# A change to a kernel

A Trainium2 kernel in raw Bass for eight cores. Each change is traced through the code before it is run; then its result is given, and at the end why.

## The inputs

From the reference program:

~~~python
kernel_name = 'mk_seq_postln_d1_jaxref_2048_e5bb43'
def setup_inputs(seed: int = 0):
    np.random.seed(seed)
    _w = jnp.asarray
    def _L0_attn_setup():
        import jax, jax.numpy as jnp
        import numpy as np
        H, KVH, DH = (16, 4, 128)
        EPS = 1e-08
        def _rmsnorm(t, gamma):
            ms = jnp.mean(t * t, axis=-1, keepdims=True)
            return t * jax.lax.rsqrt(ms + EPS) * gamma
        key = jax.random.key(seed)
        ks = jax.random.split(key, 5)
        d = H * DH
        kv_d = KVH * DH
        x = jax.random.normal(ks[0], (2, 2048, d), dtype=jnp.float32)
        Wq = jax.random.normal(ks[1], (d, d), dtype=jnp.float32) * d ** (-0.5)
        Wk = jax.random.normal(ks[2], (d, kv_d), dtype=jnp.float32) * d ** (-0.5)
        Wv = jax.random.normal(ks[3], (d, kv_d), dtype=jnp.float32) * d ** (-0.5)
        Wo = jax.random.normal(ks[4], (d, d), dtype=jnp.float32) * d ** (-0.5)
        q_gamma = jnp.ones((DH,), dtype=jnp.float32)
        k_gamma = jnp.ones((DH,), dtype=jnp.float32)
        return {'x': x, 'Wq': Wq, 'Wk': Wk, 'Wv': Wv, 'Wo': Wo, 'q_gamma': q_gamma, 'k_gamma': k_gamma}
    _L0_attn_in = _L0_attn_setup()
    def _L0_ffn_setup():
        import jax, jax.numpy as jnp
        import numpy as np
        DIM_IN = 2048
        DIM_HIDDEN = 8192
        key = jax.random.key(seed)
        k_x, k_g, k_u, k_d = jax.random.split(key, 4)
        s_in = 1.0 / np.sqrt(DIM_IN)
        s_hid = 1.0 / np.sqrt(DIM_HIDDEN)
        x = jax.random.normal(k_x, (4, 2048, DIM_IN), dtype=jnp.float32)
        w_gate = jax.random.uniform(k_g, (DIM_HIDDEN, DIM_IN), jnp.float32, -s_in, s_in)
        w_up = jax.random.uniform(k_u, (DIM_HIDDEN, DIM_IN), jnp.float32, -s_in, s_in)
        w_down = jax.random.uniform(k_d, (DIM_IN, DIM_HIDDEN), jnp.float32, -s_hid, s_hid)
        return {'x': x, 'w_gate': w_gate, 'w_up': w_up, 'w_down': w_down}
    _L0_ffn_in = _L0_ffn_setup()
    _d = {
        "L0_attn_x": _L0_attn_in["x"],
        "L0_attn_Wq": _L0_attn_in["Wq"],
        "L0_attn_Wk": _L0_attn_in["Wk"],
        "L0_attn_Wv": _L0_attn_in["Wv"],
        "L0_attn_Wo": _L0_attn_in["Wo"],
        "L0_attn_q_gamma": _L0_attn_in["q_gamma"],
        "L0_attn_k_gamma": _L0_attn_in["k_gamma"],
        "L0_ffn_w_gate": _L0_ffn_in["w_gate"],
        "L0_ffn_w_up": _L0_ffn_in["w_up"],
        "L0_ffn_w_down": _L0_ffn_in["w_down"],
    }
    _x0 = _d["L0_attn_x"]
    _d["L0_attn_x"] = jax.random.normal(jax.random.fold_in(jax.random.key(seed), 1), (2, 4096, 2048), dtype=_x0.dtype)
    del _x0
    return _d
~~~

## The kernel

This version passes the check below.

~~~python
import numpy as np
from contextlib import ExitStack
import concourse.bass as bass
import concourse.mybir as mybir
from concourse.bass_utils import run_bass_kernel_spmd
F32 = mybir.dt.float32
F16 = mybir.dt.float16
BF16 = mybir.dt.bfloat16
AX = mybir.AxisListType.X
OP = mybir.AluOpType
ACT = mybir.ActivationFunctionType
B, S, D = 2, 4096, 2048
H, KVH, DH = 16, 4, 128
HID = 8192
NT = 8
NKT = S // 128
NH = NT * H
EPS_RMS = 1e-8
EPS_LN = 1e-5
BIG = 3.0e38
PRING = 12288
TRING = 16384
def item(i):
    hg, s = i // 32, i // 4 % 8
    return hg, s, 7 - s, 4 * hg + i % 4
CH = []
NCH = []
for _i in range(NH):
    _nb = item(_i)[2] + 1
    _kb, _c = 0, 0
    while _kb < _nb:
        _w = 1 if (_nb - _kb) % 2 else 2
        CH.append((_i, _c, _kb, _w))
        _kb += _w
        _c += 1
    NCH.append(_c)
NC = len(CH)
LASTC = [max(n for n in range(NC) if CH[n][0] == i) for i in range(NH)]
MORE = [sum(NCH[j] > 2 for j in range(i + 1)) for i in range(NH)]
PTC = [sum(NCH[j] for j in range(i % 4, i + 1, 4)) for i in range(NH)]
MANY = [sum(NCH[j] > 1 for j in range(i + 1)) for i in range(NH)]
QN = 384
QD = []
_blk = 0
for _n in range(NC):
    _blk += CH[_n][3]
    _prev = QD[-1] if QD else 0
    QD.append(min(QN, int(QN * _blk / (576 * 0.96)), _prev // 16 * 16 + 16))
TM = []
for _n in range(NC):
    _q = QD[_n] - (QD[_n - 1] if _n else 0)
    _w = CH[_n][3]
    TM.append((TM[-1] if TM else 0.0) + (_w * 0.432 + 0.884 * _q if QD[_n] < QN else _w * 0.9))
def upto(times):
    return [sum(t <= TM[n] for t in times) for n in range(NC)]
def span(table, n):
    return range(table[n - 1] if n else 0, table[n])
def when_q(m):
    return TM[min(n for n in range(NC) if QD[n] >= m)]
TEND = [TM[LASTC[i]] for i in range(NH)]
NORM = upto([t + 4.0 for t in TEND])
PV0 = [0]
PVT = []
for _p in range(NH // 2):
    _k = 4 * (item(2 * _p)[2] + 1)
    _len = TEND[2 * _p + 1] - (TEND[2 * _p - 1] if _p else 0.0)
    for _j in range(_k):
        _t = TEND[2 * _p + 1] + (18.0 if _p < 52 else 13.0) + 0.6 * _len * _j / _k
        PVT.append(max(_t, PVT[-1] + (1.5 if _j == 0 else 0.0) if PVT else 0.0))
    PV0.append(PV0[-1] + _k)
VD = upto(PVT)
ZEV = [sum(PV0[p + 1] <= v for p in range(NH // 2)) for v in VD]
QEV = upto([when_q(16 * (u + 1)) for u in range(24)])
XLD = upto([when_q(16 * (u + 1)) + 0.3 for u in range(24)])
_qn = []
for _u in range(24):
    for _j in range(6):
        _qn.append(max(when_q(16 * (_u + 1)) + 5.0 + 1.2 * _j, _qn[-1] if _qn else 0.0))
QNORM = upto(_qn)
QSQ = upto([when_q(16 * (u + 1)) + 2.5 for u in range(24)])
QTR = upto([_qn[6 * u + 5] + 1.0 for u in range(24)])
WPLACE = [0, 1, 2, 3, 4, 0, 1, 2, 3, 5, 6, 4, 0, 1, 2, 3]
WNTH = [WPLACE[:k + 1].count(WPLACE[k]) for k in range(16)]
WFREE = {11: 29, 12: 30, 13: 31, 14: 32, 15: 61}
WQL = upto([60.0, TEND[31] + 20.0, TEND[31] + 50.0, when_q(4 * WFREE[11]) + 0.3,
            TEND[63] + 20.0, TEND[63] + 45.0, TEND[63] + 70.0, when_q(4 * WFREE[15]) + 0.3])
_t3 = TEND[95]
WOL = upto([_t3 + 16.0 + 12.0 * k for k in range(8)])
WOC = upto([_t3 + 16.0 + 12.0 * (k // 4) + 9.0 + 0.8 * (k % 4) for k in range(32)])
FLD = upto([when_q(QN) + 0.3 + 8.0 * k for k in range(5)])
def ring(sizes, cap):
    offs, olds, cur = [], [], 0
    for k, w in enumerate(sizes):
        if cur + w > cap:
            cur = 0
        old = [j for j in range(max(0, k - 40), k)
               if offs[j] < cur + w and cur < offs[j] + sizes[j]]
        live = []
        for j in old:
            if not any(offs[m] < offs[j] + sizes[j] and offs[j] < offs[m] + sizes[m]
                       and offs[m] <= max(offs[j], cur) and
                       offs[m] + sizes[m] >= min(offs[j] + sizes[j], cur + w)
                       for m in range(j + 1, k)):
                live.append(j)
        offs.append(cur)
        olds.append(live)
        cur += w
    return offs, olds
POFF, POLD = ring([512 * (item(i)[2] + 1) for i in range(NH)], PRING)
TOFF, TOLD = ring([1024 * (item(2 * p)[2] + 1) for p in range(NH // 2)], TRING)
def build_program():
    nc = bass.Bass("TRN2", target_bir_lowering=False,
                   dynamic_dma_scratch_size=2048)
    def inp(name, shape):
        return nc.dram_tensor(name, shape, F32, kind="ExternalInput").ap()
    xkv_d = inp("xkv", [8, 4, 128, 4, 512])
    xa_d = inp("xa", [8, 128, 2, 1024])
    xt_d = inp("xt", [NT, 128, 16, 128])
    xq_d = inp("xq", [NT, 128, D])
    wq_d = inp("wq", [16, 128, 4, 512])
    wkv_d = inp("wkv", [8, 128, 2, 1024])
    wo_d = inp("wo", [2, 8, 128, 2, 1024])
    wg_d = inp("wg", [64, 128, 16, 128])
    wu_d = inp("wu", [64, 128, 16, 128])
    wd_d = inp("wd", [64, 128, 4, 512])
    gq_d = inp("gq", [128, DH])
    gk_d = inp("gk", [128, DH])
    mask_d = inp("mask", [128, 512])
    eye_d = nc.inline_tensor(np.eye(128, dtype=np.float32), "eye").ap()
    out_d = nc.dram_tensor("out", [NT * 128, D], F32, kind="ExternalOutput").ap()
    TE, VE, SE, SY, GP = nc.tensor, nc.vector, nc.scalar, nc.sync, nc.gpsimd
    AT_C = 2176
    AT_QZ = AT_C + 3072
    AT_KV = AT_QZ + 32768
    AT_WQ = AT_KV + 65536
    AT_P = AT_WQ + 40960
    AT_XT = AT_P + 24576
    AT_PT = AT_XT + 16384
    AT_EX = AT_PT + 32768
    def at(name, shape, dtype, offset):
        return nc.alloc_sbuf_tensor_at(name, shape, dtype, offset=offset)
    gq = at("gq_s", [128, DH], F32, AT_C)
    gk = at("gk_s", [128, DH], F32, AT_C + 512)
    half = at("half", [128, 4], F32, AT_C + 1024)
    one = at("one", [128, 4], F32, AT_C + 1056)
    mx = at("mx", [128, 8, 4], F32, AT_C + 1088)
    el = at("el", [128, 8, 4], F32, AT_C + 1216)
    ww = at("ww", [128, 8, 4], F32, AT_C + 1344)
    jw = at("jw", [128, 8, 4], F32, AT_C + 1472)
    mm = at("mm", [128, 8], F32, AT_C + 1600)
    ll = at("ll", [128, 8], F32, AT_C + 1632)
    rl = at("rl", [128, 8], F32, AT_C + 1664)
    qs = at("qs", [128, 2, 4], F32, AT_C + 1696)
    qe = at("qe", [128, 2, 4], F32, AT_C + 1728)
    qr = at("qr", [128, 2, 4], F32, AT_C + 1760)
    ks = at("ks", [128, 2, 4], F32, AT_C + 2304)
    ke = at("ke", [128, 2, 4], F32, AT_C + 2336)
    kr = at("kr", [128, 2, 4], F32, AT_C + 2368)
    sa = at("sa", [128, 8, 2], F32, AT_C + 2400)
    sm = at("sm", [128, 8], F32, AT_C + 2464)
    nm = at("nm", [128, 8], F32, AT_C + 2496)
    sv = at("sv", [128, 8], F32, AT_C + 2528)
    se = at("se", [128, 8], F32, AT_C + 2560)
    rs = at("rs", [128, 8], F32, AT_C + 2592)
    sb = at("sb", [128, 8, 4], F32, AT_C + 2624)
    sc = at("sc", [128, 8, 2], F32, AT_C + 2752)
    qz = at("qz", [128, H, 1024], F16, AT_QZ)
    kv = at("kv", [128, KVH, 8192], F16, AT_KV)
    wqr = [at(f"wqr{i}", [128, 4, 512], F32, AT_WQ + 8192 * i if i < 5 else
              AT_KV + 8192 * (i - 5)) for i in range(7)]
    mask32 = at("mask32", [128, 512], F32, AT_EX)
    mask = at("mask_s", [128, 512], BF16, AT_EX + 2048)
    idm32 = at("idm32", [128, 128], F32, AT_EX + 3072)
    idm = at("idm", [128, 128], BF16, AT_EX + 3584)
    q16 = [at(f"q16_{i}", [128, 512], F16, AT_EX + 8192 + 1024 * i) for i in range(2)]
    def sem(name):
        return nc.alloc_semaphore(name)
    d_gam = sem("d_gam")
    d_mask = sem("d_mask")
    s_mask = sem("s_mask")
    s_one = sem("s_one")
    s_half = sem("s_half")
    s_gneg = sem("s_gneg")
    d_wq = [sem(f"d_wq{i}") for i in range(7)]
    d_qt = [sem(f"d_qt{i}") for i in range(2)]
    d_kt = [sem(f"d_kt{i}") for i in range(2)]
    d_xt = [sem(f"d_xt{i}") for i in range(2)]
    s_vev = sem("s_vev")
    s_qn = sem("s_qn")
    s_qsq = sem("s_qsq")
    s_qeps = sem("s_qeps")
    s_qr = sem("s_qr")
    s_qsc = sem("s_qsc")
    def square_q(u, src):
        p = u % 2
        if u >= 2:
            SE.wait_ge(d_qt[p], 16 * (u // 2))
            SE.wait_ge(s_qeps, u - 1)
        for j in range(4):
            sq = SE.activation(q16[p][:, 128 * j:128 * (j + 1)],
                               src[:, 128 * j:128 * (j + 1)], ACT.Square,
                               accum_out=qs[:, p, j:j + 1])
        sq.then_inc(s_qsq, 1)
    def normalise_q(j, u, src):
        p = u % 2
        if j == 0:
            GP.wait_ge(s_qsq, u + 1)
            GP.tensor_scalar(qe[:, p, :], qs[:, p, :], 1.0, DH * EPS_RMS,
                             OP.mult, OP.add).then_inc(s_qeps, 1)
            GP.wait_ge(s_qeps, u + 1)
            GP.tensor_tensor(qr[:, p, :], qe[:, p, :], half[:], op=OP.pow).then_inc(s_qr, 1)
        elif j < 5:
            if j == 1:
                GP.wait_ge(s_qr, u + 1)
            h = j - 1
            GP.tensor_scalar(src[:, 128 * h:128 * (h + 1)], src[:, 128 * h:128 * (h + 1)],
                             qr[:, p, h:h + 1], None, OP.mult).then_inc(s_qsc, 1)
        else:
            GP.wait_ge(s_qsc, 4 * u + 4)
            GP.tensor_tensor(q16[p][:].rearrange("p (a b) -> p a b", a=4),
                             src[:].rearrange("p (a b) -> p a b", a=4),
                             gq[:].unsqueeze(1).broadcast_to([128, 4, DH]),
                             op=OP.mult).then_inc(s_qn, 1)
    def transpose_q(u, hg, s):
        SY.wait_ge(s_qn, u + 1)
        SY.dma_start_transpose(qz[:, 4 * hg:4 * hg + 4, 128 * s:128 * (s + 1)],
                               q16[u % 2][:]).then_inc(d_qt[u % 2], 16)
    xs = [at(f"xs{i}", [128, 2, 1024], F32, (AT_XT if i < 2 else AT_P) + 8192 * (i % 2))
          for i in range(4)]
    x16 = [at(f"x16_{i}", [128, 16, 512], F16, AT_XT if i == 0 else AT_P) for i in range(2)]
    wkv = at("wkv_s", [128, 16, 1024], F16, AT_PT)
    stg = [at(f"stg{i}", [128, 2048], F32, AT_QZ + 8192 + 8192 * i) for i in range(3)]
    q32a = [at(f"q32a{i}", [128, 512], F32,
               (AT_WQ + 3 * 8192 if i < 4 else AT_P + 16384) + 2048 * (i % 4)) for i in range(8)]
    sqk = at("sqk", [128, 512], F32, AT_EX + 4096)
    k16 = [at(f"k16_{i}", [128, 512], F16, AT_EX + 6144 + 1024 * i) for i in range(2)]
    psa = nc.psum_tensor("psa", [128, 8, 512], F32)
    pa = psa.__enter__()
    d_a0 = [sem(f"d_a0_{i}") for i in range(2)]
    d_xa = [sem(f"d_xa{i}") for i in range(4)]
    d_stg = [sem(f"d_stg{i}") for i in range(3)]
    s_wkvc = sem("s_wkvc")
    s_xc = sem("s_xc")
    s_qa = sem("s_qa")
    s_qaev = sem("s_qaev")
    s_qaes = sem("s_qaes")
    s_kvmm = sem("s_kvmm")
    s_ksq = sem("s_ksq")
    s_kred = sem("s_kred")
    s_keps = sem("s_keps")
    s_kr = sem("s_kr")
    s_kn = sem("s_kn")
    def load_stage(m):
        if m >= 3:
            k = m - 3
            if k < 8:
                SE.wait_ge(s_wkvc, k + 1)
            else:
                SE.wait_ge(s_xc, k - 7)
        if m < 8:
            SE.dma_start(stg[m % 3][:], wkv_d[m].rearrange("p a b -> p (a b)")
                         ).then_inc(d_stg[m % 3], 16)
        else:
            SE.dma_start(stg[m % 3][:],
                         xkv_d[(m - 8) // 4, (m - 8) % 4].rearrange("p a b -> p (a b)")
                         ).then_inc(d_stg[m % 3], 16)
    def cast_x(k):
        kb, c = k // 4, k % 4
        VE.wait_ge(d_stg[(k + 8) % 3], 16 * ((k + 8) // 3 + 1))
        if kb < 2 and c == 0:
            VE.wait_ge(s_qa, 6 if kb == 0 else 8)
        if kb >= 2 and c == 0:
            VE.wait_ge(s_kvmm, 4 * (kb - 1))
        VE.tensor_copy(x16[kb % 2][:, 4 * c:4 * c + 4, :],
                       stg[(k + 8) % 3][:]).then_inc(s_xc, 1)
    def front_sync():
        for dc in range(2):
            SY.dma_start(wqr[0][:, dc, :], wq_d[0, :, dc, :]).then_inc(d_a0[dc], 16)
            SY.dma_start(xs[0][:, dc, :], xa_d[0, :, dc, :]).then_inc(d_a0[dc], 16)
        SY.dma_start(wqr[0][:, 2:4, :], wq_d[0, :, 2:4, :]).then_inc(d_wq[0], 16)
        SY.dma_start(xs[1][:], xa_d[1]).then_inc(d_xa[1], 16)
        SY.dma_start(gq[:], gq_d).then_inc(d_gam, 16)
        SY.dma_start(gk[:], gk_d).then_inc(d_gam, 16)
        for b in range(2, 8):
            if b % 2 == 0:
                SY.dma_start(wqr[b // 2][:], wq_d[b // 2]).then_inc(d_wq[b // 2], 16)
            if b >= 4:
                SY.wait_ge(s_qa, b - 3)
            SY.dma_start(xs[b % 4][:], xa_d[b]).then_inc(d_xa[b % 4], 16)
        SY.dma_start(mask32[:], mask_d).then_inc(d_mask, 16)
        SY.dma_start(idm32[:], eye_d).then_inc(d_mask, 16)
        for kt in range(NKT):
            SY.wait_ge(s_kn, kt + 1)
            SY.dma_start_transpose(kv[:, :, 128 * kt:128 * (kt + 1)],
                                   k16[kt % 2][:]).then_inc(d_kt[kt % 2], 16)
            if kt < 8:
                transpose_q(kt, 0, kt)
    def front_scalar():
        SE.wait_ge(d_a0[1], 32)
        for m in range(3):
            load_stage(m)
        for m in range(8):
            SE.wait_ge(d_stg[m % 3], 16 * (m // 3 + 1))
            SE.copy(wkv[:, 2 * m:2 * m + 2, :], stg[m % 3][:]).then_inc(s_wkvc, 1)
            load_stage(m + 3)
        for m in range(11, 15):
            load_stage(m)
        SE.wait_ge(s_qa, 8)
        for j in range(4, 8):
            SE.copy(q32a[j][:], pa[:, j, :]).then_inc(s_qaes, 1)
        for kt in range(NKT):
            SE.wait_ge(s_kvmm, kt + 1)
            if kt >= 1:
                SE.wait_ge(s_kred, kt)
            SE.activation(sqk[:], pa[:, 2 * (kt % 4), :], ACT.Square).then_inc(s_ksq, 1)
            SE.copy(kv[:, :, 4096 + 128 * kt:4096 + 128 * (kt + 1)],
                    pa[:, 2 * (kt % 4) + 1, :]).then_inc(s_vev, 1)
            if kt < 8:
                if kt < 4:
                    SE.wait_ge(s_qaev, kt + 1)
                else:
                    SE.wait_ge(s_qaes, kt - 3)
                square_q(kt, q32a[kt])
            if 15 + kt < 40:
                load_stage(15 + kt)
            if kt in (9, 13, 17, 21):
                b = 4 + (kt - 9) // 4
                SE.dma_start(wqr[WPLACE[b]][:], wq_d[b]).then_inc(d_wq[WPLACE[b]], 16)
            if kt in (28, 29):
                SE.dma_start(xt[kt - 28][:], xt_d[kt - 28]).then_inc(d_xt[kt - 28], 16)
    def front_vector():
        VE.memset(half[:], -0.5).then_inc(s_half, 1)
        VE.memset(one[:], -1.0).then_inc(s_one, 1)
        VE.wait_ge(d_gam, 32)
        VE.tensor_scalar(gq[:], gq[:], -1.0, None, op0=OP.mult).then_inc(s_gneg, 1)
        for k in range(4):
            cast_x(k)
        VE.wait_ge(d_mask, 32)
        VE.tensor_copy(mask[:], mask32[:])
        VE.tensor_copy(idm[:], idm32[:]).then_inc(s_mask, 1)
        VE.wait_ge(s_qa, 8)
        for j in range(4):
            VE.tensor_copy(q32a[j][:], pa[:, j, :]).then_inc(s_qaev, 1)
        for kt in range(NKT):
            if 4 + kt < 32:
                cast_x(4 + kt)
            p = kt % 2
            VE.wait_ge(s_ksq, kt + 1)
            VE.tensor_reduce(ks[:, p, :], sqk[:].rearrange("p (a b) -> p a b", a=4),
                             axis=AX, op=OP.add).then_inc(s_kred, 1)
            VE.wait_ge(s_kr, kt + 1)
            if kt >= 2:
                VE.wait_ge(d_kt[p], 16 * (kt // 2))
            for h in range(4):
                ap = VE.scalar_tensor_tensor(k16[p][:, 128 * h:128 * (h + 1)],
                                             pa[:, 2 * (kt % 4), 128 * h:128 * (h + 1)],
                                             kr[:, p, h:h + 1], gk[:],
                                             op0=OP.mult, op1=OP.mult)
            ap.then_inc(s_kn, 1)
    def front_gpsimd():
        GP.wait_ge(s_half, 1)
        GP.wait_ge(s_one, 1)
        GP.wait_ge(s_gneg, 1)
        for kt in range(NKT):
            p = kt % 2
            GP.wait_ge(s_kred, kt + 1)
            GP.tensor_scalar(ke[:, p, :], ks[:, p, :], 1.0 / DH, EPS_RMS,
                             OP.mult, OP.add).then_inc(s_keps, 1)
            GP.wait_ge(s_keps, kt + 1)
            GP.tensor_tensor(kr[:, p, :], ke[:, p, :], half[:], op=OP.pow).then_inc(s_kr, 1)
            if kt < 8:
                for j in range(6):
                    normalise_q(j, kt, q32a[kt])
    def front_tensor():
        for dc in range(16):
            b = dc // 2
            if dc < 2:
                TE.wait_ge(d_a0[dc], 32)
            if dc == 2:
                TE.wait_ge(d_wq[0], 16)
            if dc >= 4 and dc % 4 == 0:
                TE.wait_ge(d_wq[dc // 4], 16)
            if dc >= 2 and dc % 2 == 0:
                TE.wait_ge(d_xa[b % 4], 16 * (b // 4 + (0 if b == 4 else 1)))
            for s in range(NT):
                mq = TE.matmul(pa[:, s, :], xs[b % 4][:, dc % 2, 128 * s:128 * (s + 1)],
                               wqr[dc // 4][:, dc % 4, :], start=(dc == 0), stop=(dc == 15))
            if dc % 2 == 1:
                mq.then_inc(s_qa, 1)
        for kt in range(NKT):
            kb, j, o = kt // 4, kt % 4, 2 * (kt % 4)
            if j == 0:
                TE.wait_ge(s_xc, 4 * (kb + 1))
            if kt == 0:
                TE.wait_ge(s_wkvc, 8)
                TE.wait_ge(s_qaev, 2)
            if kt == 1:
                TE.wait_ge(s_qaev, 4)
            if kt == 2:
                TE.wait_ge(s_qaes, 2)
            if kt == 3:
                TE.wait_ge(s_qaes, 4)
            if kt >= 4:
                TE.wait_ge(s_kn, kt - 3)
                TE.wait_ge(s_vev, kt - 3)
            for dc in range(16):
                TE.matmul(pa[:, o, :], x16[kb % 2][:, dc, 128 * j:128 * (j + 1)],
                          wkv[:, dc, 0:512], start=(dc == 0), stop=(dc == 15))
                mk = TE.matmul(pa[:, o + 1, :], x16[kb % 2][:, dc, 128 * j:128 * (j + 1)],
                               wkv[:, dc, 512:1024], start=(dc == 0), stop=(dc == 15))
            mk.then_inc(s_kvmm, 1)
    xt = [at(f"xt{i}", [128, 16, 128], F32, AT_XT + 8192 * i) for i in range(2)]
    front_sync()
    front_scalar()
    front_vector()
    front_gpsimd()
    front_tensor()
    psa.__exit__(None, None, None)
    pr = at("pr", [128, PRING], F16, AT_P)
    pt = at("pt", [128, TRING], F16, AT_PT)
    q32 = [at(f"q32_{i}", [128, 512], F32, AT_EX + 4096 + 2048 * i) for i in range(2)]
    f = at("f", [128, NT, D], F32, AT_WQ)
    woa = at("woa", [128, 16, 1024], F16, AT_KV)
    wob = at("wob", [128, 16, 1024], F16, AT_KV + 32768)
    wst = [at(f"wst{i}", [128, 2048], F32, AT_KV + 32768 + 8192 * i) for i in range(2)]
    ctx_c = ExitStack()
    pss = [ctx_c.enter_context(nc.psum_tensor(f"pss{i}", [128, 1024], F32)) for i in range(3)]
    psv = ctx_c.enter_context(nc.psum_tensor("psv", [128, 512], F32))
    psq = ctx_c.enter_context(nc.psum_tensor("psq", [128, 512], F32))
    d_pt = [sem(f"d_pt{i}") for i in range(4)]
    d_wst = [sem(f"d_wst{i}") for i in range(2)]
    d_f = [sem(f"d_f{i}") for i in range(8)]
    s_sc = sem("s_sc")
    s_min = sem("s_min")
    s_mm = sem("s_mm")
    s_exp = sem("s_exp")
    s_ww = sem("s_ww")
    s_ll = sem("s_ll")
    s_jw = sem("s_jw")
    s_jv = sem("s_jv")
    s_rl = sem("s_rl")
    s_nrm = sem("s_nrm")
    s_pv = sem("s_pv")
    s_zev = sem("s_zev")
    s_qb = sem("s_qb")
    s_qe = sem("s_qe")
    s_woa = sem("s_woa")
    def q_matmul(m):
        u, dc = m // 16, m % 16
        idx = 4 * (1 + u // 8) + dc // 4
        if dc == 0:
            TE.wait_ge(d_xt[u % 2], 16 * (u // 2 + 1))
            if u == 0:
                TE.wait_ge(s_kn, NKT)
                TE.wait_ge(s_vev, NKT)
            if u > 0:
                TE.wait_ge(s_qe, u)
        if dc % 4 == 0 and u % 8 == 0:
            TE.wait_ge(d_wq[WPLACE[idx]], 16 * WNTH[idx])
        mq = TE.matmul(psq[:], xt[u % 2][:, dc, :], wqr[WPLACE[idx]][:, dc % 4, :],
                       start=(dc == 0), stop=(dc == 15))
        if dc % 4 == 3:
            mq.then_inc(s_qb, 1)
    def v_matmul(v):
        p = max(q for q in range(NH // 2) if PV0[q] <= v)
        kt = v - PV0[p]
        hg, s, g, _ = item(2 * p)
        if kt == 0:
            TE.wait_ge(d_pt[2 * p % 4], 16 * PTC[2 * p])
            TE.wait_ge(d_pt[(2 * p + 1) % 4], 16 * PTC[2 * p + 1])
            if p > 0:
                TE.wait_ge(s_zev, p)
            else:
                TE.wait_ge(s_vev, NKT)
        mv = TE.matmul(psv[:, 0:256], kv[:, hg, 4096 + 128 * kt:4096 + 128 * (kt + 1)],
                       pt[:, TOFF[p] + 256 * kt:TOFF[p] + 256 * (kt + 1)],
                       start=(kt == 0), stop=(kt == 4 * g + 3))
        if kt == 4 * g + 3:
            mv.then_inc(s_pv, 1)
    def joint_tensor():
        TE.wait_ge(s_mask, 1)
        for n in range(NC):
            i, c, kb, nb = CH[n]
            hg, s, g, h = item(i)
            if n < 3:
                TE.wait_ge(s_kn, NKT - 3 + n)
                TE.wait_ge(s_vev, NKT - 3 + n)
            if n == 3:
                TE.wait_ge(s_kn, NKT)
                TE.wait_ge(s_vev, NKT)
            if n >= 3:
                TE.wait_ge(s_exp, n - 2)
            if i == 0:
                TE.wait_ge(d_kt[0], 32 * (kb + nb))
                TE.wait_ge(d_kt[1], 32 * (kb + nb))
            if c == 0 and i % 4 == 0:
                TE.wait_ge(d_qt[i // 4 % 2], 16 * (i // 8 + 1))
            for j in range(nb):
                diagonal = kb + j == g
                ms = TE.matmul(pss[n % 3][:, 512 * j:512 * (j + 1)],
                               qz[:, h, 128 * s:128 * (s + 1)],
                               kv[:, hg, 512 * (kb + j):512 * (kb + j + 1)],
                               start=True, stop=not diagonal)
                if diagonal:
                    ms = TE.matmul(pss[n % 3][:, 512 * j:512 * (j + 1)], idm[:], mask[:],
                                   start=False, stop=True)
            ms.then_inc(s_sc, 1)
            for v in span(VD, n):
                v_matmul(v)
            for m in span(QD, n):
                q_matmul(m)
        for v in range(VD[-1], PV0[-1]):
            v_matmul(v)
    def normalise_p(i):
        g = item(i)[2]
        VE.wait_ge(s_rl, i + 1)
        o = POFF[i]
        for n in range(LASTC[i] - NCH[i] + 1, LASTC[i] + 1):
            _, c, kb, nb = CH[n]
            sl = pr[:, o + 512 * kb:o + 512 * (kb + nb)]
            if NCH[i] > 1:
                VE.tensor_scalar(sl, sl, ww[:, i % 8, c:c + 1], rl[:, i % 8:i % 8 + 1],
                                 op0=OP.mult, op1=OP.mult).then_inc(s_nrm, 1)
            else:
                VE.tensor_scalar(sl, sl, rl[:, i % 8:i % 8 + 1], None,
                                 op0=OP.mult).then_inc(s_nrm, 1)
    def values_out(p):
        hg, s, g, h = item(2 * p)
        SE.wait_ge(s_pv, p + 1)
        SE.copy(qz[:, h:h + 2, 128 * s:128 * (s + 1)], psv[:, 0:256]).then_inc(s_zev, 1)
    def joint_vector():
        for n in range(NC):
            i, c, kb, nb = CH[n]
            k = i % 8
            last = c == NCH[i] - 1
            VE.wait_ge(s_sc, n + 1)
            VE.tensor_reduce(mx[:, k, c:c + 1], pss[n % 3][:, 0:512 * nb],
                             axis=AX, op=OP.min).then_inc(s_min, 1)
            if last:
                if c > 0:
                    VE.wait_ge(s_min, n + 1)
                    VE.tensor_reduce(mm[:, k:k + 1], mx[:, k, 0:c + 1],
                                     axis=AX, op=OP.min).then_inc(s_mm, 1)
            for j in span(NORM, n):
                normalise_p(j)
        for j in range(NORM[-1], NH):
            normalise_p(j)
    def joint_scalar():
        for n in range(NC):
            i, c, kb, nb = CH[n]
            k = i % 8
            for p in span(ZEV, n):
                values_out(p)
            for u in span(QEV, n):
                SE.wait_ge(s_qb, 4 * (u + 1))
                if u >= 2:
                    SE.wait_ge(s_qn, 8 + u - 1)
                SE.copy(q32[u % 2][:], psq[:]).then_inc(s_qe, 1)
            if c == 0:
                for j in POLD[i]:
                    SE.wait_ge(d_pt[j % 4], 16 * PTC[j])
            SE.wait_ge(s_min, n + 1)
            SE.activation(pr[:, POFF[i] + 512 * kb:POFF[i] + 512 * (kb + nb)],
                          pss[n % 3][:, 0:512 * nb], ACT.Exp, bias=mx[:, k, c:c + 1],
                          scale=-1.0, accum_out=el[:, k, c:c + 1]).then_inc(s_exp, 1)
            if c > 0 and c == NCH[i] - 1:
                SE.wait_ge(s_mm, MANY[i])
                SE.activation(ww[:, k, 0:c + 1], mx[:, k, 0:c + 1], ACT.Exp,
                              bias=mm[:, k:k + 1], scale=-1.0).then_inc(s_ww, 1)
            for u in span(QSQ, n):
                SE.wait_ge(s_qe, u + 1)
                square_q(8 + u, q32[u % 2])
            for u in span(XLD, n):
                if u + 2 < 24:
                    SE.dma_start(xt[u % 2][:], xt_d[(u + 2) % 8]).then_inc(d_xt[u % 2], 16)
            for w in span(WQL, n):
                idx = 8 + w
                if idx == 10:
                    SE.wait_ge(s_pv, 16)
                if idx > 10:
                    SE.wait_ge(s_qb, WFREE[idx])
                SE.dma_start(wqr[WPLACE[idx]][:], wq_d[idx]).then_inc(d_wq[WPLACE[idx]], 16)
            for w in span(WOL, n):
                if w >= 2:
                    SE.wait_ge(s_woa, 4 * (w - 1))
                if w == 1:
                    SE.wait_ge(s_pv, 48)
                SE.dma_start(wst[w % 2][:], wo_d[0, w].rearrange("p a b -> p (a b)")
                             ).then_inc(d_wst[w % 2], 16)
            for s in span(FLD, n):
                if s == 0:
                    SE.wait_ge(s_qb, 96)
                SE.dma_start(f[:, s, :], xq_d[s]).then_inc(d_f[s], 16)
        for s in range(FLD[-1], 5):
            SE.dma_start(f[:, s, :], xq_d[s]).then_inc(d_f[s], 16)
        for p in range(ZEV[-1], NH // 2):
            values_out(p)
    def joint_gpsimd():
        for n in range(NC):
            i, c, kb, nb = CH[n]
            k = i % 8
            if c == NCH[i] - 1:
                if c > 0:
                    GP.wait_ge(s_ww, MANY[i])
                    GP.tensor_tensor(jw[:, k, 0:c + 1], ww[:, k, 0:c + 1], el[:, k, 0:c + 1],
                                     op=OP.mult).then_inc(s_jw, 1)
                    GP.wait_ge(s_jw, MANY[i])
                    if c == 3:
                        GP.tensor_tensor(jw[:, k, 0:2], jw[:, k, 0:2], jw[:, k, 2:4],
                                         op=OP.add).then_inc(s_jv, 1)
                    if c == 2:
                        GP.tensor_tensor(jw[:, k, 0:1], jw[:, k, 0:1], jw[:, k, 2:3],
                                         op=OP.add).then_inc(s_jv, 1)
                    if c >= 2:
                        GP.wait_ge(s_jv, MORE[i])
                    GP.tensor_tensor(ll[:, k:k + 1], jw[:, k, 0:1], jw[:, k, 1:2],
                                     op=OP.add).then_inc(s_ll, 1)
                    GP.wait_ge(s_ll, MANY[i])
                    GP.tensor_tensor(rl[:, k:k + 1], ll[:, k:k + 1], one[:, 0:1],
                                     op=OP.pow).then_inc(s_rl, 1)
                else:
                    GP.wait_ge(s_exp, n + 1)
                    GP.tensor_tensor(rl[:, k:k + 1], el[:, k, 0:1], one[:, 0:1],
                                     op=OP.pow).then_inc(s_rl, 1)
            for m in span(QNORM, n):
                normalise_q(m % 6, 8 + m // 6, q32[m // 6 % 2])
            for m in span(WOC, n):
                w, j = m // 4, m % 4
                if j == 0:
                    GP.wait_ge(d_wst[w % 2], 16 * (w // 2 + 1))
                GP.tensor_copy(woa[:, 2 * w + j // 2, 512 * (j % 2):512 * (j % 2 + 1)],
                               wst[w % 2][:, 512 * j:512 * (j + 1)]).then_inc(s_woa, 1)
    def transpose_p(i):
        p = i // 2
        g = item(i)[2]
        if i % 2 == 0 and TOLD[p]:
            SY.wait_ge(s_pv, max(TOLD[p]) + 1)
        if i >= 4:
            SY.wait_ge(d_pt[i % 4], 16 * PTC[i - 4])
        dst = pt[:, TOFF[p]:TOFF[p] + 1024 * (g + 1)].rearrange(
            "p (k h q) -> p k h q", h=2, q=128)
        for n in range(LASTC[i] - NCH[i] + 1, LASTC[i] + 1):
            _, c, kb, nb = CH[n]
            SY.wait_ge(s_nrm, n + 1)
            SY.dma_start_transpose(dst[:, 4 * kb:4 * (kb + nb), i % 2, :],
                                   pr[:, POFF[i] + 512 * kb:POFF[i] + 512 * (kb + nb)]
                                   ).then_inc(d_pt[i % 4], 16)
    def joint_sync():
        SY.wait_ge(s_vev, NKT)
        for n in range(NC):
            for i in span(NORM, n):
                transpose_p(i)
            for u in span(QTR, n):
                transpose_q(8 + u, 1 + u // 8, u % 8)
        for i in range(NORM[-1], NH):
            transpose_p(i)
    joint_sync()
    joint_scalar()
    joint_vector()
    joint_gpsimd()
    joint_tensor()
    ctx_c.close()
    yT = at("yT", [128, 16, 1024], F16, AT_PT)
    ost = [at(f"ost{i}", [128, 2048], F32, AT_PT + 8192 * i) for i in range(4)]
    y16 = [at(f"y16_{i}", [128, D], F16, AT_EX + 4096 * i) for i in range(2)]
    fst = [at(f"fst{i}", [128, 2048], F32, AT_KV + 8192 * i) for i in range(4)]
    wg16 = [at(f"wg16_{i}", [128, 16, 128], F16, AT_XT + 8192 * i) for i in range(2)]
    wu16 = [at(f"wu16_{i}", [128, 16, 128], F16, AT_XT + 8192 * i + 4096) for i in range(2)]
    ctx_d = ExitStack()
    pso = [ctx_d.enter_context(nc.psum_tensor(f"pso{i}", [128, 1024], F32)) for i in range(4)]
    d_ost = [sem(f"d_ost{i}") for i in range(4)]
    d_yt = [sem(f"d_yt{i}") for i in range(2)]
    d_fst = [sem(f"d_fst{i}") for i in range(4)]
    s_wob = sem("s_wob")
    s_o = sem("s_o")
    s_or = sem("s_or")
    s_sum = sem("s_sum")
    s_nm = sem("s_nm")
    s_var = sem("s_var")
    s_veps = sem("s_veps")
    s_rs = sem("s_rs")
    s_y = sem("s_y")
    s_y16 = sem("s_y16")
    s_wc = sem("s_wc")
    s_wdc = sem("s_wdc")
    def place_gu(n, up):
        return (2 * n if n < 2 else 3 * n - 1) + up
    def place_d(q):
        return 3 * q + 4 if q < 62 else 190 + q - 62
    ORDER = {}
    for _m in range(64):
        ORDER[place_gu(_m, 0)] = (wg_d, _m)
        ORDER[place_gu(_m, 1)] = (wu_d, _m)
        ORDER[place_d(_m)] = (wd_d, _m)
    def load_ffn(k):
        if k >= 4:
            kind, m = ORDER[k - 4]
            if kind is wd_d:
                SY.wait_ge(s_wdc, m + 1)
            else:
                SY.wait_ge(s_wc, 2 * m + (2 if kind is wu_d else 1))
        kind, m = ORDER[k]
        SY.dma_start(fst[k % 4][:], kind[m].rearrange("p a b -> p (a b)")
                     ).then_inc(d_fst[k % 4], 16)
    def cast_gu(n):
        if n >= 2:
            SE.wait_ge(s_up, n - 1)
        for up in range(2):
            k = place_gu(n, up)
            SE.wait_ge(d_fst[k % 4], 16 * (k // 4 + 1))
            SE.copy((wu16 if up else wg16)[n % 2][:], fst[k % 4][:]).then_inc(s_wc, 1)
    def out_sync():
        SY.wait_ge(s_pv, 64)
        for b in range(4):
            SY.dma_start(ost[b][:], wo_d[1, b].rearrange("p a b -> p (a b)")
                         ).then_inc(d_ost[b], 16)
        for j in range(4):
            SY.wait_ge(d_pt[j], 16 * PTC[NH - 4 + j])
        for s in range(5, 8):
            SY.dma_start(f[:, s, :], xq_d[s]).then_inc(d_f[s], 16)
        for b in range(4, 8):
            SY.wait_ge(s_wob, b - 3)
            SY.dma_start(ost[b % 4][:], wo_d[1, b].rearrange("p a b -> p (a b)")
                         ).then_inc(d_ost[b % 4], 16)
        SY.wait_ge(s_o, 8)
        for k in range(4):
            load_ffn(k)
        SY.wait_ge(s_wob, 8)
        for s in range(NT):
            SY.wait_ge(s_y16, s + 1)
            SY.dma_start_transpose(yT[:, :, 128 * s:128 * (s + 1)],
                                   y16[s % 2][:]).then_inc(d_yt[s % 2], 16)
            if s >= 4:
                load_ffn(s)
    def out_tensor():
        TE.wait_ge(s_woa, 32)
        for s in range(NT):
            TE.wait_ge(s_zev, 2 * (24 + s) + 2)
            if s == 0:
                TE.wait_ge(s_exp, NC)
            if s == 3:
                TE.wait_ge(s_zev, 64)
            if s >= 4:
                TE.wait_ge(s_or, s - 3)
            for h in range(H):
                for j in range(2):
                    mo = TE.matmul(pso[s % 4][:, 512 * j:512 * (j + 1)],
                                   qz[:, h, 128 * s:128 * (s + 1)],
                                   woa[:, h, 512 * j:512 * (j + 1)],
                                   start=(h == 0), stop=(h == H - 1))
            mo.then_inc(s_o, 1)
        TE.wait_ge(s_wob, 8)
        for s in range(NT):
            TE.wait_ge(s_or, 8 + s - 3)
            for h in range(H):
                for j in range(2):
                    mo = TE.matmul(pso[s % 4][:, 512 * j:512 * (j + 1)],
                                   qz[:, h, 128 * s:128 * (s + 1)],
                                   wob[:, h, 512 * j:512 * (j + 1)],
                                   start=(h == 0), stop=(h == H - 1))
            mo.then_inc(s_o, 1)
    def out_vector():
        for a in range(2):
            for s in range(NT):
                sl = f[:, s, 1024 * a:1024 * (a + 1)]
                VE.wait_ge(s_o, 8 * a + s + 1)
                if a == 0:
                    VE.wait_ge(d_f[s], 16)
                VE.scalar_tensor_tensor(sl, sl, 2.0, pso[s % 4][:], op0=OP.mult, op1=OP.add,
                                        accum_out=sa[:, s, a:a + 1]).then_inc(s_or, 1)
                if a == 1:
                    VE.wait_ge(s_rs, s + 1)
                    VE.tensor_scalar(f[:, s, :], f[:, s, :], nm[:, s:s + 1], rs[:, s:s + 1],
                                     op0=OP.add, op1=OP.mult).then_inc(s_y, 1)
    def out_gpsimd():
        for s in range(NT):
            GP.wait_ge(s_or, 8 + s + 1)
            GP.tensor_tensor(sm[:, s:s + 1], sa[:, s, 0:1], sa[:, s, 1:2],
                             op=OP.add).then_inc(s_sum, 1)
            GP.wait_ge(s_sum, s + 1)
            GP.tensor_scalar(nm[:, s:s + 1], sm[:, s:s + 1], -1.0 / D, 0.0,
                             OP.mult, OP.add).then_inc(s_nm, 1)
            GP.wait_ge(s_var, s + 1)
            GP.tensor_scalar(se[:, s:s + 1], sv[:, s:s + 1], 1.0 / D, EPS_LN,
                             OP.mult, OP.add).then_inc(s_veps, 1)
            GP.wait_ge(s_veps, s + 1)
            GP.tensor_tensor(rs[:, s:s + 1], se[:, s:s + 1], half[:, 0:1],
                             op=OP.pow).then_inc(s_rs, 1)
    def out_scalar():
        SE.wait_ge(s_pv, 64)
        for b in range(8):
            SE.wait_ge(d_ost[b % 4], 16 * (b // 4 + 1))
            SE.copy(wob[:, 2 * b:2 * b + 2, :], ost[b % 4][:]).then_inc(s_wob, 1)
        for s in range(NT):
            SE.wait_ge(s_nm, s + 1)
            if s >= 2:
                SE.wait_ge(d_yt[s % 2], 16 * (s // 2))
            SE.activation(y16[s % 2][:], f[:, s, :], ACT.Square, bias=nm[:, s:s + 1],
                          accum_out=sv[:, s:s + 1]).then_inc(s_var, 1)
            if s in (2, 4):
                cast_gu((s - 2) // 2)
            SE.wait_ge(s_y, s + 1)
            SE.copy(y16[s % 2][:], f[:, s, :]).then_inc(s_y16, 1)
    s_up = sem("s_up")
    out_sync()
    out_scalar()
    out_vector()
    out_gpsimd()
    out_tensor()
    ctx_d.close()
    gated = at("gated", [128, 16, 1024], F16, AT_QZ)
    wd16 = [at(f"wd16_{i}", [128, 8, 512], F16, AT_KV + 32768 + 8192 * i if i < 4 else AT_EX)
            for i in range(5)]
    gsil = at("gsil", [128, 1024], F16, AT_EX + 8192)
    jf = at("jf", [128, D], F32, AT_XT)
    ctx_e = ExitStack()
    psg = [ctx_e.enter_context(nc.psum_tensor("psg0", [128, 1024], F32))]
    psu = [ctx_e.enter_context(nc.psum_tensor("psu0", [128, 1024], F32))]
    psg.append(ctx_e.enter_context(nc.psum_tensor("psg1", [128, 1024], F32)))
    psu.append(ctx_e.enter_context(nc.psum_tensor("psu1", [128, 1024], F32)))
    d_out = [sem(f"d_out{i}") for i in range(2)]
    s_gate = sem("s_gate")
    s_silu = sem("s_silu")
    s_mult = sem("s_mult")
    s_down = sem("s_down")
    s_facc = sem("s_facc")
    s_fsum = sem("s_fsum")
    s_fsm = sem("s_fsm")
    s_fnm = sem("s_fnm")
    s_fvar = sem("s_fvar")
    s_feps = sem("s_feps")
    s_frs = sem("s_frs")
    s_fo = sem("s_fo")
    def banks(n):
        return n % 2 if n < 8 else 0
    def psd(m):
        return (psg if m % 4 < 2 else psu)[1][:, 512 * (m % 2):512 * (m % 2 + 1)]
    def ffn_sync():
        for k in range(8, 192):
            load_ffn(k)
        for t in range(NT):
            SY.wait_ge(s_fo, t + 1)
            SY.dma_start(out_d[128 * (7 - t):128 * (8 - t), :], f[:, t, :]
                         ).then_inc(d_out[t % 2], 16)
        SY.wait_ge(d_out[0], 64)
        SY.wait_ge(d_out[1], 64)
    def ffn_scalar():
        for n in range(64):
            if 2 <= n + 1 < 64:
                cast_gu(n + 1)
            SE.wait_ge(s_gate, n + 1)
            if n > 0:
                SE.wait_ge(s_mult, n)
            SE.activation(gsil[:], psg[banks(n)][:], ACT.Silu).then_inc(s_silu, 1)
        SE.wait_ge(s_up, 64)
        for t in range(NT):
            SE.wait_ge(s_fnm, t + 1)
            SE.activation(jf[:], f[:, t, :], ACT.Square, bias=nm[:, t:t + 1],
                          accum_out=sv[:, t:t + 1]).then_inc(s_fvar, 1)
    def project(ps, w16, n, a):
        for dc in range(16):
            mp = TE.matmul(ps[:, 512 * a:512 * (a + 1)], w16[n % 2][:, dc, :],
                           yT[:, dc, 512 * a:512 * (a + 1)], start=(dc == 0), stop=(dc == 15))
        return mp
    def down(m, e, d, t):
        if m >= 4:
            TE.wait_ge(s_facc, m - 3)
        for j in range(8):
            md = TE.matmul(psd(m), gated[:, (8 * e + j) % 16, 128 * t:128 * (t + 1)],
                           wd16[(4 * e + d) % 5][:, j, :], start=(j == 0), stop=(j == 7))
        md.then_inc(s_down, 1)
    def ffn_tensor():
        TE.wait_ge(s_or, 16)
        TE.wait_ge(d_yt[0], 32)
        TE.wait_ge(d_yt[1], 32)
        TE.wait_ge(s_wc, 2)
        project(psg[0], wg16, 0, 0)
        project(psu[0], wu16, 0, 0)
        TE.wait_ge(s_wc, 4)
        project(psg[1], wg16, 1, 0)
        project(psu[1], wu16, 1, 0)
        TE.wait_ge(d_yt[0], 64)
        TE.wait_ge(d_yt[1], 64)
        project(psg[0], wg16, 0, 1).then_inc(s_gate, 1)
        project(psu[0], wu16, 0, 1).then_inc(s_up, 1)
        project(psg[1], wg16, 1, 1).then_inc(s_gate, 1)
        project(psu[1], wu16, 1, 1).then_inc(s_up, 1)
        for n in range(2, 64):
            p = banks(n)
            prev = n - 2 if n <= 8 else n - 1
            TE.wait_ge(s_wc, 2 * n + 2)
            TE.wait_ge(s_silu, prev + 1)
            project(psg[p], wg16, n, 0)
            project(psg[p], wg16, n, 1).then_inc(s_gate, 1)
            TE.wait_ge(s_mult, prev + 1)
            project(psu[p], wu16, n, 0)
            project(psu[p], wu16, n, 1).then_inc(s_up, 1)
            if n >= 8:
                e, d = n // 8 - 1, n % 8 // 2
                TE.wait_ge(s_mult, 8 * e + 8)
                TE.wait_ge(s_wdc, 2 * (4 * e + d) + 2)
                for t in range(4):
                    down(4 * (n - 8) + t, e, d, 4 * (n % 2) + t)
        TE.wait_ge(s_mult, 64)
        TE.wait_ge(s_wdc, 64)
        for t in range(NT):
            for d in range(4):
                down(224 + 4 * t + d, 7, d, t)
    def cast_d(q):
        k, blk = place_d(q), q // 2
        VE.wait_ge(d_fst[k % 4], 16 * (k // 4 + 1))
        if blk == 4 and q % 2 == 0:
            VE.wait_ge(d_yt[0], 64)
            VE.wait_ge(d_yt[1], 64)
        VE.tensor_copy(wd16[blk % 5][:, 4 * (q % 2):4 * (q % 2) + 4, :],
                       fst[k % 4][:]).then_inc(s_wdc, 1)
    def ffn_vector():
        VE.wait_ge(s_o, 16)
        for n in range(64):
            cast_d(n)
            VE.wait_ge(s_silu, n + 1)
            VE.wait_ge(s_up, n + 1)
            VE.tensor_mul(gated[:, n % 16, :], gsil[:], psu[banks(n)][:]).then_inc(s_mult, 1)
            if n >= 8:
                d = n % 8 // 2
                for t in range(4):
                    m = 4 * (n - 8) + t
                    sl = f[:, 4 * (n % 2) + t, 512 * d:512 * (d + 1)]
                    VE.wait_ge(s_down, m + 1)
                    VE.tensor_add(sl, sl, psd(m)).then_inc(s_facc, 1)
        for t in range(NT):
            for d in range(4):
                m = 224 + 4 * t + d
                sl = f[:, t, 512 * d:512 * (d + 1)]
                VE.wait_ge(s_down, m + 1)
                VE.scalar_tensor_tensor(sl, sl, 1.0, psd(m), op0=OP.mult, op1=OP.add,
                                        accum_out=sb[:, t, d:d + 1]).then_inc(s_facc, 1)
                if d == 2 and t > 0:
                    last_norm(t - 1)
        last_norm(NT - 1)
    def last_norm(t):
        VE.wait_ge(s_frs, t + 1)
        VE.tensor_scalar(f[:, t, :], f[:, t, :], nm[:, t:t + 1], rs[:, t:t + 1],
                         op0=OP.add, op1=OP.mult).then_inc(s_fo, 1)
    def ffn_gpsimd():
        for t in range(NT):
            GP.wait_ge(s_facc, 224 + 4 * t + 4)
            GP.tensor_tensor(sc[:, t, :], sb[:, t, 0:2], sb[:, t, 2:4],
                             op=OP.add).then_inc(s_fsum, 1)
            GP.wait_ge(s_fsum, t + 1)
            GP.tensor_tensor(sm[:, t:t + 1], sc[:, t, 0:1], sc[:, t, 1:2],
                             op=OP.add).then_inc(s_fsm, 1)
            GP.wait_ge(s_fsm, t + 1)
            GP.tensor_scalar(nm[:, t:t + 1], sm[:, t:t + 1], -1.0 / D, 0.0,
                             OP.mult, OP.add).then_inc(s_fnm, 1)
            GP.wait_ge(s_fvar, t + 1)
            GP.tensor_scalar(se[:, t:t + 1], sv[:, t:t + 1], 1.0 / D, EPS_LN,
                             OP.mult, OP.add).then_inc(s_feps, 1)
            GP.wait_ge(s_feps, t + 1)
            GP.tensor_tensor(rs[:, t:t + 1], se[:, t:t + 1], half[:, 0:1],
                             op=OP.pow).then_inc(s_frs, 1)
    ffn_sync()
    ffn_scalar()
    ffn_vector()
    ffn_gpsimd()
    ffn_tensor()
    ctx_e.close()
    return nc
def kernel(L0_attn_x, L0_attn_Wq, L0_attn_Wk, L0_attn_Wv, L0_attn_Wo,
           L0_attn_q_gamma, L0_attn_k_gamma,
           L0_ffn_w_gate, L0_ffn_w_up, L0_ffn_w_down):
    def arr(a):
        return np.asarray(a, dtype=np.float32)
    def lay(a, shape, order):
        return np.ascontiguousarray(a.reshape(shape).transpose(order))
    x = arr(L0_attn_x)
    wq = lay(arr(L0_attn_Wq), (4, 4, 128, 4, 512), (3, 0, 2, 1, 4)).reshape(16, 128, 4, 512)
    wkv = np.concatenate([arr(L0_attn_Wk), arr(L0_attn_Wv)], axis=1)
    wkv = lay(wkv, (8, 2, 128, 1024), (0, 2, 1, 3))
    wo = lay(arr(L0_attn_Wo), (8, 2, 128, 2, 1024), (3, 0, 2, 1, 4))
    wg = lay(arr(L0_ffn_w_gate), (64, 128, 16, 128), (0, 3, 2, 1))
    wu = lay(arr(L0_ffn_w_up), (64, 128, 16, 128), (0, 3, 2, 1))
    wd = lay(arr(L0_ffn_w_down), (4, 512, 8, 2, 4, 128), (2, 0, 3, 5, 4, 1)
             ).reshape(64, 128, 4, 512)
    gq = np.ascontiguousarray(np.broadcast_to(arr(L0_attn_q_gamma), (128, DH)))
    gk = np.ascontiguousarray(np.broadcast_to(arr(L0_attn_k_gamma), (128, DH)))
    xkv = [lay(x[b], (8, 512, 4, 4, 128), (0, 2, 4, 3, 1)) for b in range(B)]
    in_maps = []
    metas = []
    for c in range(8):
        b = c % 2
        tpos = [4 * (7 - s) + c // 2 for s in range(NT)]
        rows = np.stack([x[b][128 * t:128 * (t + 1)] for t in tpos])
        xa = lay(rows, (1024, 8, 2, 128), (1, 3, 2, 0))
        xt = lay(rows, (NT, 128, 16, 128), (0, 3, 2, 1))
        mask = np.where(np.arange(512)[None, :] <= 128 * (c // 2) + np.arange(128)[:, None],
                        0.0, BIG).astype(np.float32)
        in_maps.append({
            "xkv": xkv[b], "xa": xa, "xt": xt, "xq": rows,
            "wq": wq, "wkv": wkv, "wo": wo, "wg": wg, "wu": wu, "wd": wd,
            "gq": gq, "gk": gk, "mask": mask,
        })
        metas.append((b, tpos))
    nc = build_program()
    res = run_bass_kernel_spmd(nc, in_maps, core_ids=list(range(8)))
    out = np.empty((B, S, D), dtype=np.float32)
    for c in range(8):
        b, tpos = metas[c]
        o = res.results[c]["out"]
        for s in range(NT):
            t = tpos[s]
            out[b, 128 * t:128 * (t + 1), :] = o[128 * (7 - s):128 * (8 - s), :]
    return out
~~~

## The check

Each version is built for the chip and then run in the instruction-level simulator with its race detector on. The run must end, and the outputs must be finite and agree with the reference within bounds. A version can fail by a data race, a semaphore race, a deadlock, NaN or inf, wrong values, a read of memory that it has not written, or a refusal by the build. The simulator fills memory that was never written with NaN and refuses most reads of bytes that still belong to an earlier tile.

## Change 1, to the kernel above

~~~diff
--- before.py
+++ after.py
@@ -18,7 +18,7 @@
 EPS_RMS = 1e-8
 EPS_LN = 1e-5
 BIG = 3.0e38
-PRING = 12288
+PRING = 16384
 TRING = 16384
 def item(i):
     hg, s = i // 32, i // 4 % 8
@@ -79,15 +79,16 @@
 QNORM = upto(_qn)
 QSQ = upto([when_q(16 * (u + 1)) + 2.5 for u in range(24)])
 QTR = upto([_qn[6 * u + 5] + 1.0 for u in range(24)])
-WPLACE = [0, 1, 2, 3, 4, 0, 1, 2, 3, 5, 6, 4, 0, 1, 2, 3]
+WPLACE = [0, 1, 2, 3, 0, 1, 2, 3, 4, 5, 0, 1, 2, 3, 0, 1]
 WNTH = [WPLACE[:k + 1].count(WPLACE[k]) for k in range(16)]
-WFREE = {11: 29, 12: 30, 13: 31, 14: 32, 15: 61}
-WQL = upto([60.0, TEND[31] + 20.0, TEND[31] + 50.0, when_q(4 * WFREE[11]) + 0.3,
-            TEND[63] + 20.0, TEND[63] + 45.0, TEND[63] + 70.0, when_q(4 * WFREE[15]) + 0.3])
+WFREE = {10: 29, 11: 30, 12: 31, 13: 32, 14: 63, 15: 64}
+WQL = upto([TEND[31] + 15.0, TEND[31] + 35.0, when_q(4 * WFREE[10]) + 0.3,
+            when_q(4 * WFREE[11]) + 0.3, TEND[63] + 20.0, TEND[63] + 45.0,
+            when_q(4 * WFREE[14]) + 0.3, when_q(4 * WFREE[15]) + 0.3])
 _t3 = TEND[95]
-WOL = upto([_t3 + 16.0 + 12.0 * k for k in range(8)])
-WOC = upto([_t3 + 16.0 + 12.0 * (k // 4) + 9.0 + 0.8 * (k % 4) for k in range(32)])
-FLD = upto([when_q(QN) + 0.3 + 8.0 * k for k in range(5)])
+WOL = upto([_t3 + 16.0 + 18.0 * k for k in range(8)])
+WOC = upto([_t3 + 16.0 + 18.0 * (k // 4) + 9.0 + 0.8 * (k % 4) for k in range(32)])
+FLD = upto([when_q(QN) + 0.3 + 8.0 * k for k in range(4)])
 def ring(sizes, cap):
     offs, olds, cur = [], [], 0
     for k, w in enumerate(sizes):
@@ -166,8 +167,8 @@
     sc = at("sc", [128, 8, 2], F32, AT_C + 2752)
     qz = at("qz", [128, H, 1024], F16, AT_QZ)
     kv = at("kv", [128, KVH, 8192], F16, AT_KV)
-    wqr = [at(f"wqr{i}", [128, 4, 512], F32, AT_WQ + 8192 * i if i < 5 else
-              AT_KV + 8192 * (i - 5)) for i in range(7)]
+    wqr = [at(f"wqr{i}", [128, 4, 512], F32, AT_WQ + 8192 * i if i < 4 else
+              AT_KV + 8192 * (i - 4)) for i in range(6)]
     mask32 = at("mask32", [128, 512], F32, AT_EX)
     mask = at("mask_s", [128, 512], BF16, AT_EX + 2048)
     idm32 = at("idm32", [128, 128], F32, AT_EX + 3072)
@@ -325,6 +326,8 @@
                 load_stage(15 + kt)
             if kt in (9, 13, 17, 21):
                 b = 4 + (kt - 9) // 4
+                if b == 7:
+                    SE.wait_ge(s_qn, 8)
                 SE.dma_start(wqr[WPLACE[b]][:], wq_d[b]).then_inc(d_wq[WPLACE[b]], 16)
             if kt in (28, 29):
                 SE.dma_start(xt[kt - 28][:], xt_d[kt - 28]).then_inc(d_xt[kt - 28], 16)
@@ -416,7 +419,7 @@
     front_gpsimd()
     front_tensor()
     psa.__exit__(None, None, None)
-    pr = at("pr", [128, PRING], F16, AT_P)
+    pr = at("pr", [128, PRING], F16, AT_P - 8192)
     pt = at("pt", [128, TRING], F16, AT_PT)
     q32 = [at(f"q32_{i}", [128, 512], F32, AT_EX + 4096 + 2048 * i) for i in range(2)]
     f = at("f", [128, NT, D], F32, AT_WQ)
@@ -575,9 +578,9 @@
                     SE.dma_start(xt[u % 2][:], xt_d[(u + 2) % 8]).then_inc(d_xt[u % 2], 16)
             for w in span(WQL, n):
                 idx = 8 + w
-                if idx == 10:
+                if idx == 8:
                     SE.wait_ge(s_pv, 16)
-                if idx > 10:
+                if idx >= 10:
                     SE.wait_ge(s_qb, WFREE[idx])
                 SE.dma_start(wqr[WPLACE[idx]][:], wq_d[idx]).then_inc(d_wq[WPLACE[idx]], 16)
             for w in span(WOL, n):
@@ -591,7 +594,7 @@
                 if s == 0:
                     SE.wait_ge(s_qb, 96)
                 SE.dma_start(f[:, s, :], xq_d[s]).then_inc(d_f[s], 16)
-        for s in range(FLD[-1], 5):
+        for s in range(FLD[-1], 4):
             SE.dma_start(f[:, s, :], xq_d[s]).then_inc(d_f[s], 16)
         for p in range(ZEV[-1], NH // 2):
             values_out(p)
@@ -716,7 +719,7 @@
                          ).then_inc(d_ost[b], 16)
         for j in range(4):
             SY.wait_ge(d_pt[j], 16 * PTC[NH - 4 + j])
-        for s in range(5, 8):
+        for s in range(4, 8):
             SY.dma_start(f[:, s, :], xq_d[s]).then_inc(d_f[s], 16)
         for b in range(4, 8):
             SY.wait_ge(s_wob, b - 3)
~~~

### Trace

1. The diff in order.
 - `PRING` goes from 12288 to 16384 fp16 elements, so `ring` recomputes `POFF` and `POLD`.
 - `WPLACE`, `WNTH`, `WFREE` and `WQL` re-map the query weight blocks to six buffers and change their load times.
 - `WOL` and `WOC` go from a spacing of 12.0 to 18.0. `FLD` shrinks from 5 to 4 entries.
 - `wqr` has 6 buffers: 0 to 3 at `AT_WQ`, 4 and 5 at `AT_KV`.
 - In `front_scalar`, b == 7 gains `SE.wait_ge(s_qn, 8)`.
 - `pr` moves to `AT_P - 8192`.
 - In `joint_scalar`, the `s_pv` wait moves to idx 8 and the `s_qb` wait covers idx >= 10.
 - The `f` loads split at 4: the scalar queue loads slots 0 to 3 and the sync queue slots 4 to 7.

2. Does the larger `pr` overlap a neighbour? `AT_P = AT_WQ + 40960`, so `pr` starts at AT_WQ+32768. It is 32768 bytes long and ends at AT_WQ+65536 = `AT_XT`. `wqr[0..3]` end at AT_WQ+32768. The extra 8192 bytes are the old `wqr4`, which no `wqr` buffer uses in this version. `f[:, 0:4]` fills exactly AT_WQ..+32768, and `f[:, 4]` onwards lies under `pr`. Slots 4 to 7 are loaded only after `SY.wait_ge(d_pt[j], 16 * PTC[NH - 4 + j])`, when every read of `pr` has landed. The layout closes.

3. `wqr[3]` holds `q32a[0..3]` (AT_WQ+24576). With the new `WPLACE`, b = 4..7 go to places 0, 1, 2, 3 at kt 9, 13, 17, 21. The b = 7 load overwrites `q32a[0..3]`. `SE.wait_ge(s_qn, 8)` means gpsimd has read all eight `q32a`, and its own `s_qsq` waits cover the scalar reads. Can that wait hang? The eighth `s_qn` needs `s_kred` 8 and `s_qsq` 8, both from kt 7 or earlier. It closes.

4. `WFREE`. `s_qb` rises once per four matmuls. At u = 7, quarter k ends at 29+k, which gives 29 to 32 for places 0 to 3 (idx 10 to 13). idx 14 reuses place 0, held by idx 10, quarter 2 of u = 15: 60+3 = 63. idx 15 gives 64. `WNTH` for idx 4 is 2, and the front issues 16 on `d_wq[0]` before it; idx 8 and 9 have 1, idx 10 to 13 have 3, idx 14 and 15 have 4. The counts agree.

5. idx 8 now waits `s_pv` 16 on the scalar queue at T+15, T being `TEND[31]`. Can tensor reach it while scalar stalls? `QD` is int(25/36 × blocks), with caps at multiples of 16. After block 144, `TM` runs T+1.75, 3.50, 6.13, 7.88, 9.62, 12.26, 14.00 (block 158), 16.64 (160), 18.38 (162), 20.13 (164). The stall falls in the block-160 chunk, after its Exp. Pair 14 begins at 16.07 and ends at T+16.55, inside that same chunk, so `values_out(14)` precedes the stall. Pair 15 runs from T+18.05 to 19.18, in the block-162 and block-164 chunks. Tensor may run three chunks past the last Exp, and in the block-164 chunk the value matmuls precede `q_matmul(112)`, which waits `s_qe` 7. The margin is thin, but this does not hang. If float rounding made `QD` 99 at block 144, pair 14 would end at 17.44 against 17.52, and it still closes.

6. The remaining `WQL` order. `upto` counts times, so loads issue in index order at the sorted times. idx 8 is at T+15, then 9, 10, 11 at about T+25 to T+35, before idx 8's first use near block 186. For idx 14 and 15, `QD` grows by at most 2 per chunk, so m = 264 and m = 268 come several chunks after `when_q(256)`. Scalar issues both in time. The bytes of `wqr[4]` and `wqr[5]` are K and V of head group 0, freed by `s_pv` 16 and by the scores already observed through `s_min`. This closes.

7. `WOL` and `WOC` spread over a longer period. Are all of them still inside the joint phase? Both are consumed only by `span(WOL, n)` and `span(WOC, n)`. Unlike `FLD`, `ZEV`, `NORM` and `VD`, no loop after the chunk loop picks up leftovers. The question becomes `TM[-1] - _t3`.

8. `_t3 = TEND[95]` is at block 432, with `QD` 300. Blocks 433 to 552 belong to slots 0 to 4 of the last head group (32+28+24+20+16 = 120). At block 552, `QD` is int(383.33) = 383. The sum is 120 × 0.432 + 83 × 0.884 = 51.84 + 73.37 = 125.21. Block 553 gives int(384.03) = 384 = `QN`, so the last 24 blocks cost 0.9 each, 21.6. `TM[-1]` is about `_t3` + 146.8, or 147.7 if rounding puts `QD` at 299 at block 432.

9. `WOL`, w = 7: 16 + 126 = 142, which is below 146.8, so the eighth load is issued. `WOC`, k = 27: 16 + 108 + 9 + 2.4 = 135.4, in range. k = 28: 16 + 126 + 9 = 151.0, beyond 146.8; k = 31 is 153.4. Thus `WOC[-1]` is 28, and gpsimd never emits the four copies for w = 7. With the old spacing, k = 31 stood at 16 + 84 + 9 + 2.4 = 111.4, well inside.

10. Consequence. `s_woa` is incremented only by those copies and stops at 28. `joint_scalar` asks at most `4 * (w - 1)` = 24, so the joint phase finishes. Then `out_tensor` opens with `TE.wait_ge(s_woa, 32)`, which can never be met. No `s_o` arrives, so `out_vector` stays at `s_o` 1, and `out_sync` at `SY.wait_ge(s_o, 8)`. `out_gpsimd` waits on `s_or`, and `out_scalar` on `s_nm` after its `wob` copies.

11. Does anything fail earlier? `woa` covers `wqr[4..5]`, last read at u = 15; gpsimd is ordered after that through `s_qb`, `s_qe` and `s_qsq`. The `f` loads wait `s_qb` 96. `POLD` follows the new ring size with the same `d_pt` waits. No earlier fault appears.

12. The missing four casts are fixed by the schedule tables, hence certain on every run. The forecast is that tensor waits for ever on `s_woa` 32 at the start of the output projection.

Verdict before the run: it deadlocks (chance of passing: 4 in 100).

### Result

The version failed with a data race.

~~~text
RaceCondition: Single-core race (core 0)
WRITE(wob_2290) without proper synchronization with prior op WRITE(wst1_2292) that updates d_wst1 to 64, but this WRITE only waited on d_wst1 >= 48. The prior op is SDMA packets on HWDGE queue of Activation (qActDynamicHW) engines 0,1,2,3,4,5,6,7,8,9,10,11,12,13,14,15 (#85 on engine 0).
Prior Instruction I-4743 : ACT DMACopy out=[dt.float32@wst1_2292_set:[[2048, 128], [1, 2048]]] in=[dt.float32@wo_set+1835008:[[2048, 128], [1, 2048]]] queue=qActDynamicHW mode=Copy oob_is_err=True cce_op=AluOpType.bypass single_packet=False ant_dge_precooked=True  update:S[d_wst1]+=16
Current Instruction I-10048 : ACT TensorCopy out=[dt.float16@wob_2290_set+4096:[[16384, 128], [1, 2048]]] in=[dt.float32@ost2_9979_set:[[2048, 128], [1, 2048]]]  update:S[s_wob]++1
~~~

## Trying a fix

Step 9 found it: `WOC[-1]` is 28. Without the w=7 casts, `wob` b=2 overwrites `wst1` knowing only `d_wst1` 48, from w=5, not 64. Late casts need a leftover loop and a scalar wait on `s_woa` 32, because `s_pv` 64 no longer follows them through `s_rl`.

~~~diff
--- before.py
+++ after.py
@@ -634,4 +634,10 @@
                 GP.tensor_copy(woa[:, 2 * w + j // 2, 512 * (j % 2):512 * (j % 2 + 1)],
                                wst[w % 2][:, 512 * j:512 * (j + 1)]).then_inc(s_woa, 1)
+        for m in range(WOC[-1], 32):
+            w, j = m // 4, m % 4
+            if j == 0:
+                GP.wait_ge(d_wst[w % 2], 16 * (w // 2 + 1))
+            GP.tensor_copy(woa[:, 2 * w + j // 2, 512 * (j % 2):512 * (j % 2 + 1)],
+                           wst[w % 2][:, 512 * j:512 * (j + 1)]).then_inc(s_woa, 1)
     def transpose_p(i):
         p = i // 2
@@ -792,4 +798,5 @@
     def out_scalar():
         SE.wait_ge(s_pv, 64)
+        SE.wait_ge(s_woa, 32)
         for b in range(8):
             SE.wait_ge(d_ost[b % 4], 16 * (b // 4 + 1))
~~~

The loop emits casts 28 to 31 after `d_wst1` reaches 64, so `s_woa` reaches 32 for tensor and scalar, and every `wob` write follows the reads of `wst`. The eighth load is issued at 142, before about 146.8, so no wait is circular. The remaining risk is a second fault in the output phase, mainly in the moved load of `f[:, 4]` over `pr`; the `d_pt` waits appear to cover it. Chance of passing: 90 in 100.

The patched version passed the check.

The passing run confirms the lost casts as the cause and, though it was not on a chip, shows both the race and the coming `s_woa` hang gone. The patch cures the fault and keeps the spacing of 18.0. The scalar wait is a little wider than needed: `wob` b = 0 and 1 need only `s_woa` 28, and b = 4 to 7 lie outside `wst`. Neither hunk was tested alone.

## Why change 1 failed

The deciding rule is the Trainium skill's DMA page: a DMA's data has landed only at its semaphore's full count, and here no wait for load 7's full count led to the `wob` cast that reuses its bytes. Up to its `wob` casts, `out_scalar` itself waits only for `s_pv` and `d_ost`. In the kernel before the change, the Pool wait inside the last casts came before later `s_rl` increments, and these led through `s_nrm`, `d_pt` and `s_pv` 64 to that cast. The order was never written down as a wait on `s_woa`.

The lost increments are a second fault of the same omission, with its own rule: a wait for at least a count ends only if the code emits that many increments. A chip would be harmed regardless: by the code `s_woa` stops at 28 and `TE.wait_ge(s_woa, 32)` hangs (not run).

The trace in hindsight. Steps 7 to 9 found the lost casts; step 10 followed only the lost increments. It says "`out_scalar` on `s_nm` after its `wob` copies" and assumed those copies harmless, although they run before that stop and do not wait on `s_woa`. Step 11, "No earlier fault appears", never visited `wob` over `wst`, an overlap that the printed offsets show. The detector therefore reports the race before the stall can be declared, and step 12 ranked the hang first for the same reason. The hang is absent from the patched version, whose loop after the chunks emits the last four casts. Step 5's conclusion that the scalar queue does not hang on `s_pv` 16 agrees with both runs: in the failing one that queue reached the `wob` copies, and the patched version ended with the same `WQL` times.

To carry over. When a schedule change drops trailing instructions, list the waits lost with them as well as the increments, and check whether any instruction, on whatever engine, reuses that buffer before the resulting hang is reached.
